# A change to a kernel

A Trainium2 kernel in Tile for eight cores. Each change is traced through the code before it is run; then its result is given, and at the end why.

## The reference

~~~python
import numpy as np
import jax
import jax.numpy as jnp
def _softmax(x, axis=-1):
    return jax.nn.softmax(x, axis=axis)
def _gelu(x):
    return jax.nn.gelu(x, approximate=True)
def _silu(x):
    return jax.nn.silu(x)
def _sigmoid(x):
    return jax.nn.sigmoid(x)
def _layernorm(x, axis=-1, eps=1e-05):
    m = jnp.mean(x, axis=axis, keepdims=True)
    v = jnp.var(x, axis=axis, keepdims=True)
    return (x - m) / jnp.sqrt(v + eps)
def _scatter_add(tgt, idx, src, axis=0):
    return tgt.at[idx].add(src)
def _segment_sum(src, seg, n):
    return jax.ops.segment_sum(src, seg, n)
kernel_name = 'mk_adaln_d1_jaxref_r8_79fd5a'
def setup_float32(seed: int=0):
    np.random.seed(seed)
    _w = jnp.asarray
    def _L0_attn_setup():
        import jax, jax.numpy as jnp
        import numpy as np
        B, S, E = (2, 256, 128)
        H, W_SIZE = (16, 128)
        D = E // H
        key = jax.random.key(0)
        ks = jax.random.split(key, 7)
        std = 1.0 / np.sqrt(E)
        return {'x': jax.random.normal(ks[0], (B, S, E), dtype=jnp.float32), 'Wq': jax.random.normal(ks[1], (E, E), dtype=jnp.float32) * std, 'bq': jax.random.normal(ks[2], (E,), dtype=jnp.float32) * std, 'Wk': jax.random.normal(ks[3], (E, E), dtype=jnp.float32) * std, 'bk': jax.random.normal(ks[4], (E,), dtype=jnp.float32) * std, 'Wv': jax.random.normal(ks[5], (E, E), dtype=jnp.float32) * std, 'bv': jax.random.normal(ks[6], (E,), dtype=jnp.float32) * std}
    _L0_attn_in = _L0_attn_setup()
    def _L0_ffn_setup():
        import jax, jax.numpy as jnp
        import numpy as np
        D_MODEL = 128
        N_EXPERTS = 8
        TOP_K = 2
        FFN_HIDDEN = 4 * D_MODEL
        key = jax.random.key(0)
        ks = jax.random.split(key, 6)
        def xavier(k, shape):
            fan_in, fan_out = (shape[-2], shape[-1])
            lim = jnp.sqrt(6.0 / (fan_in + fan_out))
            return jax.random.uniform(k, shape, jnp.float32, -lim, lim)
        x = jax.random.normal(ks[0], (4, 256, D_MODEL), jnp.float32)
        w_gate = xavier(ks[1], (N_EXPERTS, D_MODEL))
        W1 = xavier(ks[2], (N_EXPERTS, D_MODEL, FFN_HIDDEN))
        b1 = jnp.zeros((N_EXPERTS, FFN_HIDDEN), jnp.float32)
        W2 = xavier(ks[3], (N_EXPERTS, FFN_HIDDEN, D_MODEL))
        b2 = jnp.zeros((N_EXPERTS, D_MODEL), jnp.float32)
        return {'x': x, 'w_gate': w_gate, 'W1': W1, 'b1': b1, 'W2': W2, 'b2': b2}
    _L0_ffn_in = _L0_ffn_setup()
    _L0_c = _w((lambda *s: np.random.randn(*s).astype(np.float32) * 0.05)(32, 128))
    _L0_wmod = _w((lambda *s: np.random.randn(*s).astype(np.float32) * 0.05)(128, 6 * 128) * 128 ** (-0.5))
    _d = {'L0_attn_x': _L0_attn_in['x'], 'L0_attn_Wq': _L0_attn_in['Wq'], 'L0_attn_bq': _L0_attn_in['bq'], 'L0_attn_Wk': _L0_attn_in['Wk'], 'L0_attn_bk': _L0_attn_in['bk'], 'L0_attn_Wv': _L0_attn_in['Wv'], 'L0_attn_bv': _L0_attn_in['bv'], 'L0_ffn_w_gate': _L0_ffn_in['w_gate'], 'L0_ffn_W1': _L0_ffn_in['W1'], 'L0_ffn_b1': _L0_ffn_in['b1'], 'L0_ffn_W2': _L0_ffn_in['W2'], 'L0_ffn_b2': _L0_ffn_in['b2'], 'L0_c': _L0_c, 'L0_wmod': _L0_wmod}
    _x0 = _d['L0_attn_x']
    _d['L0_attn_x'] = jax.random.normal(jax.random.fold_in(jax.random.key(0), 1), (32, 256, 128), dtype=_x0.dtype)
    del _x0
    return _d
def reference_float32(L0_attn_x, L0_attn_Wq, L0_attn_bq, L0_attn_Wk, L0_attn_bk, L0_attn_Wv, L0_attn_bv, L0_ffn_w_gate, L0_ffn_W1, L0_ffn_b1, L0_ffn_W2, L0_ffn_b2, L0_c, L0_wmod):
    def _L0_attn_ref(x, Wq, bq, Wk, bk, Wv, bv):
        import jax, jax.numpy as jnp
        import numpy as np
        B, S, E = (2, 256, 128)
        H, W_SIZE = (16, 128)
        D = E // H
        b, s, e = x.shape
        scale = jnp.float32(D) ** (-0.5)
        q = (x @ Wq.T + bq).reshape(b, H, s, D)
        k = (x @ Wk.T + bk).reshape(b, H, s, D)
        v = (x @ Wv.T + bv).reshape(b, H, s, D)
        i = jnp.arange(s)[:, None]
        j = jnp.arange(s)[None, :]
        mask = (j >= i - W_SIZE) & (j < i + W_SIZE)
        qk = jnp.einsum('bhid,bhjd->bhij', q, k)
        scores = jnp.where(mask, qk, 0.0) * scale
        probs = jax.nn.softmax(scores, axis=-1)
        out = jnp.einsum('bhij,bhjd->bhid', probs, v)
        out = out.transpose(0, 2, 1, 3).reshape(b, s, e)
        return out
    def _L0_ffn_ref(x, w_gate, W1, b1, W2, b2):
        import jax, jax.numpy as jnp
        import numpy as np
        D_MODEL = 128
        N_EXPERTS = 8
        TOP_K = 2
        FFN_HIDDEN = 4 * D_MODEL
        B, S, D = x.shape
        flat_x = x.reshape(-1, D)
        gate = jax.nn.softmax(flat_x @ w_gate.T, axis=-1)
        topk_scores, topk_idx = jax.lax.top_k(gate, TOP_K)
        cw = (jax.nn.one_hot(topk_idx, N_EXPERTS, dtype=flat_x.dtype) * topk_scores[..., None]).sum(axis=1)
        h = jax.nn.gelu(jnp.einsum('td,edh->teh', flat_x, W1) + b1, approximate=False)
        y = jnp.einsum('teh,ehd->ted', h, W2) + b2
        out = jnp.einsum('ted,te->td', y, cw)
        return out.reshape(B, S, D)
    x = L0_attn_x
    mod = (_silu(L0_c) @ L0_wmod).reshape(L0_c.shape[0], 6, 1, -1)
    sa, ca, ga, sb, cb, gb = (mod[:, 0], mod[:, 1], mod[:, 2], mod[:, 3], mod[:, 4], mod[:, 5])
    ga = (2 * (ga >= 0) - 1) * jnp.maximum(jnp.abs(ga), 0.25)
    gb = (2 * (gb >= 0) - 1) * jnp.maximum(jnp.abs(gb), 0.25)
    h = _layernorm(x, axis=-1) * (1 + ca) + sa
    x = x + ga * _L0_attn_ref(h, L0_attn_Wq, L0_attn_bq, L0_attn_Wk, L0_attn_bk, L0_attn_Wv, L0_attn_bv)
    h = _layernorm(x, axis=-1) * (1 + cb) + sb
    x = x + gb * _L0_ffn_ref(h, L0_ffn_w_gate, L0_ffn_W1, L0_ffn_b1, L0_ffn_W2, L0_ffn_b2)
    return x
_drawn_inputs = setup_float32
def setup_float32(seed=0):
    import zlib
    import numpy as np
    out = dict(_drawn_inputs(seed))
    spreads = {'L0_ffn_b1': (0.0, 0.764), 'L0_ffn_b2': (0.0, 0.611)}
    factors = {'L0_attn_bq': 8.0, 'L0_attn_bk': 8.0, 'L0_attn_bv': 8.0}
    for name, (base, spread) in spreads.items():
        noise = np.random.default_rng([zlib.crc32(name.encode()), seed]).standard_normal(out[name].shape)
        drawn = base * np.exp(spread * noise) if base else spread * noise
        out[name] = jnp.asarray(drawn.astype(out[name].dtype))
    for name, factor in factors.items():
        out[name] = (out[name] * factor).astype(out[name].dtype)
    return out
def setup_inputs():
    return {k: jnp.asarray(v).astype(jnp.bfloat16) for k, v in setup_float32(0).items()}
def reference(**inputs):
    out = reference_float32(**{k: v.astype(jnp.float32) for k, v in inputs.items()})
    return jax.tree.map(lambda v: v.astype(jnp.bfloat16), out)
~~~

## The kernel

This version passes the check below. Lines that stand in the diff are not repeated here, as marked.

~~~python
import concourse.bass as bass
from concourse import mybir
from concourse.bass import MemoryType
F32 = mybir.dt.float32
BF16 = mybir.dt.bfloat16
I32 = mybir.dt.int32
ALU = mybir.AluOpType
ACTF = mybir.ActivationFunctionType
ENG = mybir.EngineType
AXX = mybir.AxisListType.X
NB = 4
S = 256
E = 128
H = 16
D = 8
NX = 8
HC = 4
SCALE = float(D) ** -0.5
LIMIT = 128
def input_shard_spec():
    shard = ("core_a", "core_b", "hbm")
    return {"L0_attn_x": (shard, None, None), "L0_c": (shard, None)}
def kernel(tc, ins, outs):
    nc = tc.nc
    x, out = ins["L0_attn_x"], outs[0]
    with (
        tc.sbuf_pool(name="const", bufs=1) as cp,
        tc.sbuf_pool(name="work", bufs=2) as wp,
        tc.sbuf_pool(name="probs", bufs=5) as pp,
        tc.sbuf_pool(name="gel", bufs=10) as gp,
        tc.psum_pool(name="ps_s", bufs=2) as ps_s,
        tc.psum_pool(name="ps_o", bufs=2) as ps_o,
        tc.psum_pool(name="ps_t", bufs=2) as ps_t,
    ):
        xn = cp.tile([128, 2, NB, E], BF16, name="xn")
        xr = cp.tile([128, NB, 2, E], BF16, name="xr")
        c_sb = cp.tile([NB, E], BF16, name="c_sb")
        wq_sb = cp.tile([128, 3, E], BF16, name="wq_sb")
        wmod_sb = cp.tile([128, 6, E], BF16, name="wmod_sb")
        w1_sb = cp.tile([128, NX, 512], BF16, name="w1_sb")
        w2_sb = cp.tile([128, NX * HC, E], BF16, name="w2_sb")
        b1_sb = cp.tile([NX * HC, 128], BF16, name="b1_sb")
        b2_sb = cp.tile([NX, E], BF16, name="b2_sb")
        wg_sb = cp.tile([NX, E], BF16, name="wg_sb")
        b16 = cp.tile([16, 3, D], BF16, name="b16")
        xv = x.rearrange("b (i p) e -> i p b e", p=128)
        nc.sync.dma_start(out=xn[:, 0], in_=xv[0])
        nc.scalar.dma_start(out=c_sb[:], in_=ins["L0_c"][:, :])
        nc.scalar.dma_start(out=wmod_sb[:], in_=ins["L0_wmod"].rearrange("k (n e) -> k n e", n=6))
        for i, n in ((1, "k"), (0, "q")):
            nc.sync.dma_start(out=wq_sb[:, i, :], in_=ins["L0_attn_W" + n][:, :])
        for i, n in ((1, "k"), (0, "q"), (2, "v")):
            nc.sync.dma_start(out=b16[:, i, :], in_=ins["L0_attn_b" + n].rearrange("(g d) -> g d", d=D))
        nc.sync.dma_start(out=wq_sb[:, 2, :], in_=ins["L0_attn_Wv"][:, :])
        nc.sync.dma_start(out=xn[:, 1], in_=xv[1])
        nc.sync.dma_start(out=xr[:], in_=x.rearrange("b (p r) e -> p b r e", r=2))
        nc.sync.dma_start(out=wg_sb[:], in_=ins["L0_ffn_w_gate"][:, :])
        nc.sync.dma_start(out=b1_sb[:], in_=ins["L0_ffn_b1"].rearrange("e (h p) -> (e h) p", p=128))
        nc.sync.dma_start(out=b2_sb[:], in_=ins["L0_ffn_b2"][:, :])
        nc.sync.dma_start(out=w1_sb[:], in_=ins["L0_ffn_W1"].rearrange("e d h -> d e h"))
        nc.sync.dma_start(out=w2_sb[:], in_=ins["L0_ffn_W2"].rearrange("e (h p) d -> p (e h) d", p=128))
        ident = cp.tile([128, 128], BF16, name="ident")
        nc.gpsimd.memset(ident[:], 0.0)
        nc.gpsimd.affine_select(out=ident[:], in_=ident[:], pattern=[[-1, 128]], compare_op=ALU.not_equal, fill=1.0, base=0, channel_multiplier=1)
        warm = cp.tile([128, 512], BF16, name="warm")
        nc.vector.memset(warm[:], 0.0)
        scr = cp.tile([128, 1], F32, name="scr")
        nc.scalar.activation(scr[:], warm[:, 0:1], ACTF.Exp)
        wpad = cp.tile([128, 3, 16, 32], BF16, name="wpad")
        nc.vector.memset(wpad[:], 0.0)
# ... lines 71 to 77 stand in the diff
        ones1 = cp.tile([128, 1], BF16, name="ones1")
        nc.vector.memset(ones1[:], 1.0)
        vT = cp.tile([128, S, H], BF16, name="vT")
        qT = cp.tile([128, S, H], BF16, name="qT")
        kT = cp.tile([128, S, H], BF16, name="kT")
        v_sb = cp.tile([128, NB, H, 2, 9], BF16, name="v_sb")
        m01 = cp.tile([128, 2, S], F32, name="m01")
        ms = tc.manual_schedule(engines={ENG.PE, ENG.Activation, ENG.DVE, ENG.Pool})
        ms.__enter__()
        def tps(dtype=F32, shape=(128, 512), name="t"):
            return ps_t.tile(list(shape), dtype, name=name, tag="t")
        def dummy(n, ap):
            for _ in range(n):
                nc.tensor.matmul(ap, warm[:, 0:128], warm[:], start=True, stop=True)
        warm_ps = ps_o.tile([128, 512], F32, name="warm_ps", tag="o")
        dummy(5, warm_ps[:])
        pc = tps(BF16, (128, 8), name="p_c")
        nc.tensor.transpose(pc[:, 0:NB], c_sb[:], ident[0:NB, 0:NB])
# ... lines 96 to 103 stand in the diff
            rs = wp.tile([128, n], F32, name="rs", tag="rs" + tag)
            for i, s in enumerate(srcs):
                nc.vector.bn_stats(st[:, i, :], s)
# ... lines 107 to 154 stand in the diff
                dst = hT[:, b, th * 128 : th * 128 + 128]
                if act:
# ... lines 157 to 168 stand in the diff
                for c in range(NB):
                    nc.tensor.matmul(p[32 * c : 32 * c + 32, gi, :], wpad[:, i, gh * 8 + gi, :], hT[:, c, tq * 64 : tq * 64 + 64], start=first, stop=first or gi == 7)
        def bias_mm(p, i, gh):
            for c in range(NB):
                nc.tensor.matmul(p[32 * c : 32 * c + 32].rearrange("p g t -> p (g t)"), bpad[:, i, c, :], e16[:, gh * 8 : gh * 8 + 8, :].rearrange("p g t -> p (g t)"), start=True, stop=False)
        def spread_out(p, i, tq, gh, eng):
            dst = QKV[i][:, tq * 64 : tq * 64 + 64, gh * 8 : gh * 8 + 8].rearrange("p t g -> p g t")
            if eng == "a":
                nc.scalar.copy(dst, p)
            else:
                nc.vector.tensor_tensor(dst, p, bsp[:, i, gh * 8 : gh * 8 + 8][:, :, None].to_broadcast([128, 8, 64]), ALU.add)
        def spread(i, tq, gh, eng="v"):
            p = tps(F32, (128, 8, 64), name="p_sp")
            if eng == "a":
                bias_mm(p, i, gh)
            spread_mm(p, i, tq, gh, eng != "a")
            spread_out(p[:], i, tq, gh, eng)
        def v_heads(tq):
            pv = tps(F32, (128, 256), name="p_v")
            for k in range(8):
                h, jb = tq * 4 + k // 2, k % 2
                nc.tensor.matmul(
                    pv[:, k * 32 : (k + 1) * 32],
                    vT[:, h * 16 + jb * 8 : h * 16 + jb * 8 + 8, :].rearrange("p t g -> p (t g)"),
                    ident[:].rearrange("p (c x) -> p c x", c=4)[:, :, 0:8],
                    start=True, stop=True,
                )
            nc.vector.tensor_copy(
                v_sb[:, :, tq * 4 : tq * 4 + 4, :, 0:8].rearrange("p c h j d -> p c (h j) d"),
                pv[:].rearrange("p (k c d) -> p c k d", c=4, d=8),
            )
        at = cp.tile([128, NB, 2, E], F32, name="at")
        recs = cp.tile([128, 2, 2, 2, 2, 8], F32, name="recs")
        x1 = cp.tile([128, NB, 2, E], F32, name="x1")
        h2T = cp.tile([128, NB, S], BF16, name="h2T")
        cw = cp.tile([128, NB, 2, NX], F32, name="cw")
        gates = cp.tile([128, 2, NB, E], F32, name="gates")
        qv = qT[:].rearrange("p t g -> p (t g)")
        kv = kT[:].rearrange("p t g -> p (t g)")
        one_reg = nc.gpsimd.to_reg(1.0)
        units = []
        for th in range(2):
            for pr in range(2):
                for h in range(th * 8, th * 8 + 8):
                    units.append((pr, th, h))
        st_ps, st_P, st_o, st_post = {}, {}, {}, []
        def emit_qk(u, warmer=False):
            pr, th, h = units[u]
# ... lines 217 to 230 stand in the diff
            P = pp.tile([128, 2, 2, S], BF16, name="P")
            st_P[u] = P
            nc.scalar.activation(P[:], st_ps.pop(u)[:], ACTF.Exp, scale=SCALE)
            nc.gpsimd.affine_select(out=P[:, :, 0, 128:256], in_=P[:, :, 0, 128:256], pattern=[[0, 2], [-1, 128]], compare_op=ALU.is_ge, fill=one_reg, base=0, channel_multiplier=1)
            nc.gpsimd.affine_select(out=P[:, :, 1, 0:128], in_=P[:, :, 1, 0:128], pattern=[[0, 2], [1, 128]], compare_op=ALU.is_gt, fill=one_reg, base=0, channel_multiplier=-1)
        def emit_pv(u):
            pr, th, h = units[u]
            hh = h % 8
            if hh == 0:
                st_o[(pr, th)] = ps_o.tile([128, 2, 2, 8, 9], F32, name="o_ps", tag="o")
            o = st_o[(pr, th)]
            P = st_P.pop(u)
            Pv = P[:].rearrange("p c j (i r) -> p c j r i", r=2)
            for ci in range(2):
                for r in range(2):
                    for jb in range(2):
                        nc.tensor.matmul(o[:, ci, r, hh, :], Pv[:, ci, jb, r, :], v_sb[:, pr * 2 + ci, h, jb, :], start=(jb == 0), stop=(jb == 1))
            if hh == 7:
                rec = recs[:, pr, th]
                nc.vector.reciprocal(rec, o[:, :, :, :, 8])
                cols = slice(th * 64, th * 64 + 64)
                for ci in range(2):
                    nc.vector.tensor_tensor(
                        at[:, pr * 2 + ci, :, cols].rearrange("p r (h d) -> p r h d", d=D),
                        o[:, ci, :, :, 0:8],
                        rec[:, ci][:, :, :, None].to_broadcast([128, 2, 8, D]), ALU.mult)
                residual(pr, cols)
        def residual(pr, cols):
            n = cols.stop - cols.start
            bs = slice(2 * pr, 2 * pr + 2)
            nc.vector.tensor_tensor(x1[:, bs, :, cols], at[:, bs, :, cols], gates[:, 0, bs, cols][:, :, None, :].to_broadcast([128, 2, 2, n]), ALU.mult)
            nc.vector.tensor_tensor(x1[:, bs, :, cols], x1[:, bs, :, cols], xr[:, bs, :, cols], ALU.add)
        def guard(dst):
            rv = recs[:].rearrange("p z a b c d -> p (z a b c d)")
            g1 = wp.tile([128, 128], F32, name="g1_")
            nc.vector.tensor_scalar(g1[:], rv, 1e-30, None, ALU.is_ge)
            g2 = wp.tile([128, 128], F32, name="g2_")
            nc.vector.scalar_tensor_tensor(g2[:], rv, 1e20, g1[:], ALU.is_le, ALU.mult)
            nc.vector.tensor_reduce(dst, g2[:], AXX, ALU.min)
        def safe_attention():
            with tc.For_i(0, H, 1) as h:
                qs = wp.tile([128, S], BF16, name="qs")
                nc.vector.tensor_copy(qs[:], qv[:, bass.ds(h * 256, 256)])
                ks = wp.tile([128, S], BF16, name="ks")
                nc.vector.tensor_copy(ks[:], kv[:, bass.ds(h * 256, 256)])
                vs = wp.tile([128, NB, 1, 2, 9], BF16, name="vs")
                nc.vector.tensor_copy(vs[:], v_sb[:, :, bass.ds(h, 1), :, :])
                for c in range(NB):
                    s = tps(F32, (128, 2, S), name="f_s")
                    for r in range(2):
                        nc.tensor.matmul(s[:, r, :], qs[32 * c : 32 * c + D, r::2], ks[32 * c : 32 * c + D, :], start=True, stop=True)
                    sm = wp.tile([128, 2, S], F32, name="f_sm")
                    nc.vector.tensor_tensor(sm[:], s[:], m01[:], ALU.mult)
                    nm = wp.tile([128, 2], F32, name="f_nm")
                    nc.vector.reduce_max(nm[:], sm[:], axis=AXX)
                    nc.vector.tensor_scalar(nm[:], nm[:], -SCALE, None, ALU.mult)
                    Pf = wp.tile([128, 2, S], BF16, name="f_P")
                    for r in range(2):
                        nc.scalar.activation(Pf[:, r, :], sm[:, r, :], ACTF.Exp, bias=nm[:, r : r + 1], scale=SCALE)
                    pt = tps(BF16, (128, 2, 2, 128), name="f_pt")
                    for r in range(2):
                        for jb in range(2):
                            nc.tensor.transpose(pt[:, r, jb, :], Pf[:, r, jb * 128 : jb * 128 + 128], ident[:])
                    PT = wp.tile([128, 2, 2, 128], BF16, name="f_PT")
                    nc.vector.tensor_copy(PT[:], pt[:])
                    po = tps(F32, (128, 2, 16), name="f_o")
                    for r in range(2):
                        for jb in range(2):
                            nc.tensor.matmul(po[:, r, 0:9], PT[:, r, jb, :], vs[:, c, 0, jb, :], start=(jb == 0), stop=(jb == 1))
                    fr = wp.tile([128, 2, 1], F32, name="f_r")
                    nc.vector.reciprocal(fr[:], po[:, :, 8:9])
                    nc.vector.tensor_tensor(at[:, c, :, bass.ds(h * 8, 8)], po[:, :, 0:8], fr[:].to_broadcast([128, 2, D]), ALU.mult)
# ... lines 303 to 316 stand in the diff
            pl = tps(F32, (128, 4, NX), name="p_l")
            for i, (c, r) in enumerate(tiles):
                nc.tensor.matmul(pl[:, i, :], h2T[:, c, r * 128 : (r + 1) * 128], wgT[:], start=True, stop=True)
            lg = wp.tile([128, 4, NX], F32, name="lg")
            nc.vector.tensor_copy(lg[:], pl[:])
            m8 = wp.tile([128, 4, 8], F32, name="m8")
            for i in range(4):
                nc.vector.max(m8[:, i, :], lg[:, i, :])
            sh4 = [128, 4, NX]
            df = wp.tile(sh4, F32, name="df")
            nc.vector.tensor_tensor(df[:], lg[:], m8[:, :, 0:1].to_broadcast(sh4), ALU.subtract)
            sel = wp.tile(sh4, F32, name="sel")
            nc.vector.tensor_tensor(sel[:], lg[:], m8[:, :, 1:2].to_broadcast(sh4), ALU.is_ge)
            yield
            tt = wp.tile(sh4, F32, name="tt")
            nc.scalar.activation(tt[:], df[:], ACTF.Tanh, scale=0.5)
            yield
            den = wp.tile(sh4, F32, name="den")
            nc.vector.tensor_scalar(den[:], tt[:], -1.0, 1.0, ALU.mult, ALU.add)
            nc.vector.reciprocal(den[:], den[:])
            ex = wp.tile(sh4, F32, name="ex")
            nc.vector.scalar_tensor_tensor(ex[:], tt[:], 1.0, den[:], ALU.add, ALU.mult)
            sm = wp.tile([128, 4, 1], F32, name="sm")
            nc.vector.reduce_sum(sm[:], ex[:], axis=AXX)
            nc.vector.reciprocal(sm[:], sm[:])
            nc.vector.tensor_tensor(ex[:], ex[:], sel[:], ALU.mult)
            nc.vector.tensor_tensor(cw[:, cs[0] : cs[1] + 1].rearrange("p a r e -> p (a r) e"), ex[:], sm[:].to_broadcast(sh4), ALU.mult)
            yield
        smal = cp.tile([128, 64], F32, name="smal")
        wgT = cp.tile([128, NX], BF16, name="wgT")
        b1T = smal[:, 0:32]
        def small_T():
            p = tps(BF16, (128, 64), name="p_sm")
            nc.tensor.transpose(p[:, 0:32], b1_sb[:], ident[0:32, 0:32])
            nc.tensor.transpose(p[:, 32:40], wg_sb[:], ident[0:NX, 0:NX])
            nc.vector.tensor_copy(smal[:, 0:40], p[:, 0:40])
            nc.vector.tensor_copy(wgT[:], smal[:, 32:40])
        def gate_rows():
            g2 = mod[:, 2::3, :]
            sg = cp.tile([128, 2, NB], F32, name="g_sg")
            nc.vector.tensor_scalar(sg[:], g2, 0.0, 0.5, ALU.is_ge, ALU.subtract)
            ab = cp.tile([128, 2, NB], F32, name="g_ab")
            nc.vector.tensor_tensor(ab[:], g2, sg[:], ALU.mult)
            gc = cp.tile([128, 2, NB], F32, name="g_c")
            nc.vector.tensor_scalar(ab[:], ab[:], 4.0, 0.5, ALU.mult, ALU.max)
            nc.vector.tensor_tensor(gc[:], ab[:], sg[:], ALU.mult)
            hi = cp.tile([128, 2, NB], BF16, name="g_hi")
            nc.vector.tensor_copy(hi[:], gc[:])
            lo = cp.tile([128, 2, NB], BF16, name="g_lo")
            nc.vector.tensor_tensor(lo[:], gc[:], hi[:], ALU.subtract)
            yield
            for i in range(2):
                for hb in range(2):
                    p = tps(F32, (128, 2, 128), name="p_gt")
                    for b in range(2):
                        for k, part in enumerate((hi, lo)):
                            nc.tensor.matmul(p[:, b, :], part[:, i, 2 * hb + b : 2 * hb + b + 1].to_broadcast([128, 128]), ident[:], start=(k == 0), stop=(k == 1))
                    nc.vector.tensor_copy(gates[:, i, 2 * hb : 2 * hb + 2], p[:])
                    yield
        vdone = set()
        def vh(tq):
# ... lines 378 to 424 stand in the diff
            for t in range(4):
                nc.tensor.transpose(pcw[0:NX, t * 128 : (t + 1) * 128], cwb[:, t, :], ident[:])
            cwT = wp.tile([NX, 512], BF16, name="cwT")
            nc.vector.tensor_copy(cwT[:], pcw[0:NX, :])
            yield
# ... lines 430 to 436 stand in the diff
            ph = ps_s.tile([128, 2, 512], F32, name="p_h", tag="s")
            phs[(half, e, hp)] = ph
            for k in range(2):
                hc = hp * 2 + k
                nc.tensor.matmul(ph[:, k, :], w1_sb[:, e, hc * 128 : (hc + 1) * 128], rhs, start=True, stop=True)
        def gelu(half, e, hp):
            ph = phs.pop((half, e, hp))
            for k in range(2):
                hc = hp * 2 + k
                g = gp.tile([128, 512], BF16, name="g")
                nc.scalar.activation(g[:], ph[:, k, :], ACTF.Gelu, bias=b1T[:, e * HC + hc : e * HC + hc + 1])
                gs_of.setdefault((half, e), []).append(g)
        def g2(half, e, part):
# ... lines 450 to 461 stand in the diff
                av = acc[:, 2 * bi : 2 * bi + 2, :]
                nc.vector.tensor_tensor(av, av, gates[:, 1, half * 2 + bi, :][:, None, :].to_broadcast([128, 2, E]), ALU.mult)
                nc.vector.tensor_tensor(obs[half][:, bi * 256 : bi * 256 + 256].rearrange("p (r e) -> p r e", r=2), av, x1[:, half * 2 + bi], ALU.add)
        ov = out.rearrange("(k h b) (p r) e -> h p k b r e", k=8, h=2, r=2)
        def gather(half):
            ev, iv = everys[half][:], obs[half][:]
            with tc.collective(replica_groups=[list(range(8))], shared_outs=[ev], sems=1) as cc:
                (recv,) = cc.sems
                cc.remote_dma_broadcast_einops(ev, iv, remote_sem=recv, repeat="R p f -> S p R f")
                cc.wait_inc(recv, 16, acquire=[ev])
            for b in range(2):
                nc.sync.dma_start(out=ov[half][:, :, b].rearrange("p k r e -> p k (r e)"), in_=everys[half][:, :, b * 256 : b * 256 + 256])
        pa = ps_s.tile([128, 2, 8, 64], F32, name="p_k0", tag="s")
        pb_ = ps_s.tile([128, 2, 8, 64], F32, name="p_q0", tag="s")
        for gh in range(2):
            bias_mm(pa[:, gh], 1, gh)
        for gh in range(2):
            spread_mm(pa[:, gh], 1, 0, gh, False)
            spread_out(pa[:, gh], 1, 0, gh, "a")
            spread_mm(pb_[:, gh], 0, 0, gh, True)
            spread_out(pb_[:, gh], 0, 0, gh, "v")
        spread(1, 1, 0, "a")
        emit_qk(0)
        NU = len(units)
# ... lines 486 to 512 stand in the diff
        g1(*halfsteps[0])
        pend = []
        for k, (half, e, hp) in enumerate(halfsteps):
# ... lines 516 to 532 stand in the diff
                nc.vector.tensor_reduce(ok8[:], everys[0][:, :, 4 * E], AXX, ALU.min)
                pg = tps(F32, (128, 8), name="p_g")
                nc.tensor.matmul(pg[0:1, 0:1], ok8[:], ones1[:], start=True, stop=True)
                fl = wp.tile([1, 1], I32, name="fl")
                nc.vector.tensor_copy(fl[:], pg[0:1, 0:1])
        g2(1, NX - 1, 0)
        g2(1, NX - 1, 1)
        finish_half(1)
        ms.__exit__(None, None, None)
        gather(1)
        good = nc.values_load(fl[:], min_val=0, max_val=128)
        with tc.If(good < LIMIT):
            safe_attention()
            for pr in range(2):
                residual(pr, slice(0, E))
# ... lines 548 to 555 stand in the diff
                        g1(half, e, hp)
# ... lines 557 to 561 stand in the diff
~~~

## The check

Each version is built for the chip and then run in the instruction-level simulator with its race detector on. The run must end, and the outputs must be finite and agree with the reference within bounds. A version can fail by a data race, a semaphore race, a deadlock, NaN or inf, wrong values, a read of memory that it has not written, or a refusal by the build. The simulator fills memory that was never written with NaN and refuses most reads of bytes that still belong to an earlier tile. Tile gives a tile its slot at its first write; tiles of one tag take their slots in the order in which the code first writes them, while other ready work may be reordered; a deadlock over slots is found when the kernel is built.

## Change 1, to the kernel above

~~~diff
--- before.py
+++ after.py
@@ -71,7 +71,7 @@
         bpad = cp.tile([16, 3, 4, 32], BF16, name="bpad")
         nc.vector.memset(bpad[:], 0.0)
         e16 = cp.tile([16, 16, 64], BF16, name="e16")
-        nc.gpsimd.memset(e16[:], 0.0)
+        nc.vector.memset(e16[:], 0.0)
         nc.gpsimd.affine_select(out=e16[:], in_=e16[:], pattern=[[-1, 16], [0, 64]], compare_op=ALU.not_equal, fill=1.0, base=0, channel_multiplier=1)
         half8 = cp.tile([128, 8], F32, name="half8")
         nc.vector.memset(half8[:], -0.5)
@@ -96,8 +96,7 @@
         th_ = cp.tile([128, NB], F32, name="th_")
         nc.scalar.activation(th_[:], pc[:, 0:NB], ACTF.Tanh, scale=0.5)
         silu2 = cp.tile([128, NB], BF16, name="silu2")
-        eps_st = {}
-        def ln_stats(srcs, tag):
+        def stats2(srcs, tag):
             n = len(srcs)
             st = wp.tile([128, n, 6], F32, name="st", tag="st" + tag)
             mv = wp.tile([128, n, 2], F32, name="mv", tag="mv" + tag)
@@ -107,48 +106,55 @@
             for i in range(n):
                 nc.vector.bn_aggr(mv[:, i, :], st[:, i, :])
             nc.vector.tensor_scalar(rs[:], mv[:, :, 1], 1e-5, None, ALU.add)
+            return mv, rs
+        def rsqrt(rs):
+            n = rs.shape[1]
             nc.gpsimd.tensor_tensor(rs[:], rs[:], half8[:, 0:n], ALU.pow)
-            return mv, rs
-        nc.gpsimd.memset(v_sb[:, :, :, :, 8:9], 1.0)
-        nc.gpsimd.memset(m01[:], 1.0)
-        nc.gpsimd.affine_select(out=m01[:], in_=m01[:], pattern=[[-1, 2], [1, S]], compare_op=ALU.is_ge, fill=0.0, base=128, channel_multiplier=-2)
-        nc.gpsimd.affine_select(out=m01[:], in_=m01[:], pattern=[[1, 2], [-1, S]], compare_op=ALU.is_gt, fill=0.0, base=128, channel_multiplier=2)
-        ln0 = [ln_stats([xn[:, 0, b, :] for b in (2 * k, 2 * k + 1)], "a%d" % k) for k in range(2)]
-        nc.vector.scalar_tensor_tensor(silu2[:], th_[:], 1.0, pc[:, 0:NB], ALU.add, ALU.mult)
+        def weight_T(i):
+            p = tps(BF16, (128, 128), name="p_w")
+            nc.tensor.transpose(p[:], wq_sb[:, i, :], ident[:])
+            return p
+        pk = weight_T(1)
+        nc.scalar.copy(wpad[:, 1, :, 0:D], pk[:].rearrange("p (g d) -> p g d", d=D))
+        pq = weight_T(0)
+        nc.scalar.copy(wpad[:, 0, :, 0:D], pq[:].rearrange("p (g d) -> p g d", d=D))
+        dummy(2, warm_ps[:])
+        ln0 = []
+        for k in range(2):
+            ln0.append(stats2([xn[:, 0, b, :] for b in (2 * k, 2 * k + 1)], "a%d" % k))
+            rsqrt(ln0[k][1])
+            if k == 0:
+                nc.vector.scalar_tensor_tensor(silu2[:], th_[:], 1.0, pc[:, 0:NB], ALU.add, ALU.mult)
         pm = tps(F32, (128, 6, NB), name="pm")
         for n in range(6):
             nc.tensor.matmul(pm[:, n, :], wmod_sb[:, n, :], silu2[:], start=True, stop=True)
         mod = cp.tile([128, 6, NB], F32, name="mod")
-        dummy(2, warm_ps[:])
         nc.vector.tensor_scalar(mod[:], pm[:], 0.5, None, ALU.mult)
         nc.vector.tensor_scalar(mod[:, 1::3, :], mod[:, 1::3, :], 1.0, None, ALU.add)
-        def weight_T(i):
-            p = tps(BF16, (128, 128), name="p_w")
-            nc.tensor.transpose(p[:], wq_sb[:, i, :], ident[:])
+        dummy(1, warm_ps[:])
+        bsp = cp.tile([128, 3, 16], F32, name="bsp")
+        def bias_setup():
+            nc.gpsimd.tensor_copy(bpad[:, :, :, 0:D], b16[:][:, :, None, :].to_broadcast([16, 3, 4, D]))
+            pbs = tps(F32, (128, 3, 16), name="p_bs")
+            for i in (1, 0, 2):
+                nc.tensor.matmul(pbs[:, i, :], bpad[:, i].rearrange("g c d -> g (c d)"), ident[0:16, 0:16], start=True, stop=True)
+            nc.vector.tensor_copy(bsp[:], pbs[:])
+        def late_consts():
+            nc.gpsimd.memset(v_sb[:, :, :, :, 8:9], 1.0)
+            nc.gpsimd.memset(m01[:], 1.0)
+            nc.gpsimd.affine_select(out=m01[:], in_=m01[:], pattern=[[-1, 2], [1, S]], compare_op=ALU.is_ge, fill=0.0, base=128, channel_multiplier=-2)
+            nc.gpsimd.affine_select(out=m01[:], in_=m01[:], pattern=[[1, 2], [-1, S]], compare_op=ALU.is_gt, fill=0.0, base=128, channel_multiplier=2)
+        hT = cp.tile([128, NB, S], BF16, name="hT")
+        def ln1_z(th, k, mv, rs):
+            z = wp.tile([128, 2, E], BF16, name="z1", tag="z1%d" % k)
+            for i in range(2):
+                nc.vector.tensor_scalar(z[:, i, :], xn[:, th, 2 * k + i, :], mv[:, i, 0:1], rs[:, i : i + 1], ALU.subtract, ALU.mult)
+            return z
+        def ln1_T(z):
+            p = tps(BF16, (128, 2, 128), name="p_z")
+            for i in range(2):
+                nc.tensor.transpose(p[:, i, :], z[:, i, :], ident[:])
             return p
-        dummy(2, warm_ps[:])
-        pk = weight_T(1)
-        nc.scalar.copy(wpad[:, 1, :, 0:D], pk[:].rearrange("p (g d) -> p g d", d=D))
-        pq = weight_T(0)
-        nc.scalar.copy(wpad[:, 0, :, 0:D], pq[:].rearrange("p (g d) -> p g d", d=D))
-        nc.gpsimd.tensor_copy(bpad[:, :, :, 0:D], b16[:][:, :, None, :].to_broadcast([16, 3, 4, D]))
-        pbs = tps(F32, (128, 3, 16), name="p_bs")
-        for i in (1, 0, 2):
-            nc.tensor.matmul(pbs[:, i, :], bpad[:, i].rearrange("g c d -> g (c d)"), ident[0:16, 0:16], start=True, stop=True)
-        bsp = cp.tile([128, 3, 16], F32, name="bsp")
-        nc.scalar.copy(bsp[:], pbs[:])
-        pvw = weight_T(2)
-        nc.scalar.copy(wpad[:, 2, :, 0:D], pvw[:].rearrange("p (g d) -> p g d", d=D))
-        dummy(2, warm_ps[:])
-        hT = cp.tile([128, NB, S], BF16, name="hT")
-        def ln1_apply(th, stats):
-            for k, (mv, rs) in enumerate(stats):
-                z = wp.tile([128, 2, E], BF16, name="z1", tag="z1%d" % k)
-                p = tps(BF16, (128, 2, 128), name="p_z")
-                for i in range(2):
-                    nc.vector.tensor_scalar(z[:, i, :], xn[:, th, 2 * k + i, :], mv[:, i, 0:1], rs[:, i : i + 1], ALU.subtract, ALU.mult)
-                    nc.tensor.transpose(p[:, i, :], z[:, i, :], ident[:])
-                yield p
         def ln1_evac(th, k, p, act):
             for i in range(2):
                 b = 2 * k + i
@@ -157,12 +163,11 @@
                     nc.scalar.activation(dst, p[:, i, :], ACTF.Identity, scale=mod[:, 1, b : b + 1], bias=mod[:, 0, b : b + 1])
                 else:
                     nc.vector.tensor_scalar(dst, p[:, i, :], mod[:, 1, b : b + 1], mod[:, 0, b : b + 1], ALU.mult, ALU.add)
-        pzs = []
-        for p in ln1_apply(0, ln0):
-            pzs.append(p)
-            dummy(1, warm_ps[:])
-        ln1_evac(0, 0, pzs[0], True)
-        ln1_evac(0, 1, pzs[1], False)
+        for k in range(2):
+            z = ln1_z(0, k, *ln0[k])
+            ln1_evac(0, k, ln1_T(z), k == 0)
+        bias_setup()
+        late_consts()
         QKV = (qT, kT, vT)
         def spread_mm(p, i, tq, gh, first):
             for gi in range(8):
@@ -217,14 +222,14 @@
             s = ps_s.tile([128, 2, 2, S], F32, name="s_ps", tag="s")
             st_ps[u] = s
             if warmer:
-                dummy(1, s[:, 0].rearrange("p a b -> p (a b)"))
+                nc.tensor.matmul(s[:, 0, 0, :], warm[:, 0:128], warm[:, 0:256], start=True, stop=True)
             for jb in range(2):
                 for ci in range(2):
                     c = pr * 2 + ci
                     nc.tensor.matmul(
                         s[:, ci, jb, :],
-                        kv[32 * c : 32 * c + D, h * 256 + jb * 128 : h * 256 + jb * 128 + 128],
-                        qv[32 * c : 32 * c + D, h * 256 : h * 256 + 256],
+                        kv[32 * c : 32 * c + 32, h * 256 + jb * 128 : h * 256 + jb * 128 + 128],
+                        qv[32 * c : 32 * c + 32, h * 256 : h * 256 + 256],
                         start=True, stop=True,
                     )
         def emit_exp(u):
@@ -303,14 +308,17 @@
         def post(pr):
             cs = (2 * pr, 2 * pr + 1)
             tiles = [(c, r) for c in cs for r in range(2)]
-            mv, rs = ln_stats([x1[:, c, r, :] for c, r in tiles], "b")
+            mv, rs = stats2([x1[:, c, r, :] for c, r in tiles], "b")
+            yield
+            rsqrt(rs)
             yield
             z = wp.tile([128, 4, E], BF16, name="z2", tag="z2")
-            p = tps(BF16, (128, 4, 128), name="p_z2")
             for i, (c, r) in enumerate(tiles):
                 nc.vector.tensor_scalar(z[:, i, :], x1[:, c, r, :], mv[:, i, 0:1], rs[:, i : i + 1], ALU.subtract, ALU.mult)
+            yield
+            p = tps(BF16, (128, 4, 128), name="p_z2")
+            for i in range(4):
                 nc.tensor.transpose(p[:, i, :], z[:, i, :], ident[:])
-            yield
             for i, c in enumerate(cs):
                 nc.vector.tensor_scalar(h2T[:, c, :], p[:, 2 * i : 2 * i + 2].rearrange("p a b -> p (a b)"), mod[:, 4, c : c + 1], mod[:, 3, c : c + 1], ALU.mult, ALU.add)
             yield
@@ -378,47 +386,50 @@
             v_heads(tq)
             vdone.add(tq)
         def ln_th1():
-            stats = [ln_stats([xn[:, 1, b, :] for b in (2 * k, 2 * k + 1)], "a%d" % k) for k in range(2)]
-            yield
-            ps = list(ln1_apply(1, stats))
+            stats = [stats2([xn[:, 1, b, :] for b in (2 * k, 2 * k + 1)], "a%d" % k) for k in range(2)]
+            yield
+            for _, rs in stats:
+                rsqrt(rs)
+            yield
+            zs = [ln1_z(1, k, *stats[k]) for k in range(2)]
             yield
             for k in range(2):
-                ln1_evac(1, k, ps[k], False)
-            yield
+                ln1_evac(1, k, ln1_T(zs[k]), False)
+            yield
+        def pair(i, tq):
+            def f():
+                for gh in range(2):
+                    spread(i, tq, gh)
+            return f
         l1, gr = ln_th1(), gate_rows()
         bg = {
-            0: [lambda: spread(2, 0, 0), lambda: spread(2, 0, 1)],
-            1: [lambda: vh(0), lambda: spread(1, 1, 1)],
-            2: [lambda: spread(0, 1, 0), lambda: spread(0, 1, 1)],
-            3: [lambda: spread(2, 1, 0)],
-            4: [lambda: spread(2, 1, 1)],
-            5: [lambda: vh(1), lambda: next(l1)],
-            6: [lambda: next(l1), lambda: next(gr)],
-            7: [lambda: next(l1), lambda: next(gr)],
-            8: [lambda: next(gr), small_T],
-            9: [lambda: spread(1, 2, 0)],
-            10: [lambda: spread(1, 2, 1)],
-            11: [lambda: spread(0, 2, 0)],
-            12: [lambda: spread(0, 2, 1)],
-            13: [lambda: spread(2, 2, 0)],
-            14: [lambda: spread(2, 2, 1)],
-            15: [lambda: vh(2), lambda: spread(1, 3, 0)],
-            16: [lambda: spread(1, 3, 1)],
-            17: [lambda: spread(0, 3, 0)],
-            18: [lambda: spread(0, 3, 1)],
-            19: [lambda: spread(2, 3, 0)],
-            20: [lambda: spread(2, 3, 1)],
-            21: [lambda: vh(3), lambda: next(gr)],
+            0: [pair(2, 0)],
+            1: [lambda: spread(1, 1, 1)],
+            2: [lambda: vh(0), pair(0, 1)],
+            4: [pair(2, 1), lambda: next(gr)],
+            5: [lambda: next(l1)],
+            6: [lambda: vh(1), lambda: next(l1), lambda: next(gr)],
+            7: [lambda: next(gr)],
+            8: [lambda: next(l1)],
+            9: [lambda: next(l1)],
+            10: [pair(1, 2)],
+            11: [pair(0, 2)],
+            12: [small_T],
+            13: [pair(2, 2)],
+            14: [pair(1, 3)],
+            15: [lambda: vh(2)],
+            16: [pair(0, 3)],
+            18: [pair(2, 3)],
+            20: [lambda: vh(3), lambda: next(gr)],
             22: [lambda: next(gr)],
         }
+        warm_slots = {1, 3, 5, 7, 8, 9, 12, 15, 17, 19, 20, 21, 22, 27, 28, 29, 30, 31}
         NC0 = 4 * E + 2
         obs = [cp.tile([128, NC0 if hf == 0 else 4 * E], BF16, name="ob%d" % hf) for hf in range(2)]
         everys = [cp.tile([128, 8, NC0 if hf == 0 else 4 * E], BF16, name="every%d" % hf) for hf in range(2)]
         nc.gpsimd.memset(obs[0][:, 4 * E : NC0], 1.0)
         accs, pys, gs_of, phs = {}, {}, {}, {}
         def ffn_bias(half):
-            acc = wp.tile([128, 4, E], F32, name="acc")
-            accs[half] = acc
             cwb = wp.tile([128, 4, NX], BF16, name="cwb")
             nc.vector.tensor_copy(cwb[:], cw[:, 2 * half : 2 * half + 2].rearrange("p a r e -> p (a r) e"))
             pcw = tps(BF16, (128, 512), name="p_cw")
@@ -430,7 +441,7 @@
             pb = tps(F32, (128, 4, E), name="p_b")
             for t in range(4):
                 nc.tensor.matmul(pb[:, t, :], cwT[:, t * 128 : (t + 1) * 128], b2_sb[:], start=True, stop=True)
-            nc.vector.tensor_copy(acc[:], pb[:])
+            nc.vector.tensor_tensor(accs[half][:], accs[half][:], pb[:], ALU.add)
             yield
         def g1(half, e, hp):
             rhs = h2T[:, 2 * half : 2 * half + 2, :].rearrange("p a b -> p (a b)")
@@ -450,12 +461,18 @@
             if part == 0:
                 pys[(half, e)] = ps_o.tile([128, 4, E], F32, name="p_y", tag="o")
             py, gs = pys[(half, e)], gs_of[(half, e)]
+            if e == 0 and part == 0:
+                accs[half] = wp.tile([128, 4, E], F32, name="acc")
             acc = accs[half]
             for t in (2 * part, 2 * part + 1):
                 for hc in range(HC):
                     nc.tensor.matmul(py[:, t, :], gs[hc][:, t * 128 : (t + 1) * 128], w2_sb[:, e * HC + hc, :], start=(hc == 0), stop=(hc == HC - 1))
             for t in (2 * part, 2 * part + 1):
-                nc.vector.scalar_tensor_tensor(acc[:, t, :], py[:, t, :], cw[:, 2 * half + t // 2, t % 2, e : e + 1], acc[:, t, :], ALU.mult, ALU.add)
+                wcol = cw[:, 2 * half + t // 2, t % 2, e : e + 1]
+                if e == 0:
+                    nc.vector.tensor_scalar(acc[:, t, :], py[:, t, :], wcol, None, ALU.mult)
+                else:
+                    nc.vector.scalar_tensor_tensor(acc[:, t, :], py[:, t, :], wcol, acc[:, t, :], ALU.mult, ALU.add)
         def finish_half(half):
             acc = accs[half]
             for bi in range(2):
@@ -486,27 +503,23 @@
         pvn = 0
         for u in range(NU):
             emit_exp(u)
-            if u == 3 or u == 15 or u == 19:
-                for f in bg.pop(u, ()):
-                    f()
             if u + 1 < NU:
-                emit_qk(u + 1, u > 22)
+                emit_qk(u + 1, u in warm_slots)
+            for f in bg.get(u, ()):
+                f()
+            lag = 1 if u in (24,) else 2
             n = 0
-            while n < 2 and pvn <= u - 2 and units[pvn][2] // 4 in vdone:
+            while n < 2 and pvn <= u - lag and units[pvn][2] // 4 in vdone:
                 emit_pv(pvn)
                 pvn += 1
                 n += 1
-            for f in bg.pop(u, ()):
-                f()
-            if pvn == 24 and not st_post:
-                st_post.append(post(0))
-            elif st_post:
+            if u >= 26:
+                if not st_post:
+                    st_post.append(post(0))
                 next(st_post[0], None)
         while pvn < NU:
             emit_pv(pvn)
             pvn += 1
-        for _ in st_post[0]:
-            pass
         guard(obs[0][:, 4 * E : 4 * E + 1])
         b0, b1, post1 = ffn_bias(0), ffn_bias(1), post(1)
         halfsteps = [(half, e, hp) for half in range(2) for e in range(NX) for hp in range(2)]
@@ -516,17 +529,19 @@
             gelu(half, e, hp)
             if k + 1 < len(halfsteps):
                 g1(*halfsteps[k + 1])
-            if k < 2:
-                next(b0)
+            if k < 3:
+                next(st_post[0], None)
             if k >= 2:
                 ph, pe, _ = halfsteps[k - 2]
                 g2(ph, pe, hp)
                 if pe == NX - 1 and hp == 1:
                     finish_half(ph)
                     gather(ph)
-            if 2 < k:
+            if 3 <= k:
+                next(b0, None)
+            if 3 <= k:
                 next(post1, None)
-            if 13 < k:
+            if 20 <= k:
                 next(b1, None)
             if k == 30:
                 ok8 = wp.tile([128, 1], BF16, name="ok8")
@@ -548,8 +563,6 @@
                 for _ in post(pr):
                     pass
             for half in range(2):
-                for _ in ffn_bias(half):
-                    pass
                 for e in range(NX):
                     gs_of.pop((half, e), None)
                     for hp in range(2):
@@ -557,5 +570,7 @@
                         gelu(half, e, hp)
                     for part in range(2):
                         g2(half, e, part)
+                for _ in ffn_bias(half):
+                    pass
                 finish_half(half)
                 gather(half)
~~~

### Trace

1. The hunks in order:
 - `e16` memset moves from Pool to DVE.
 - `ln_stats` splits into `stats2` (DVE) and `rsqrt` (Pool). The block from `weight_T` to `ln1_evac` is reordered. `bias_setup`, `late_consts`, `ln1_z` and `ln1_T` are new. Tag "t" slots change order.
 - The first LN drive is rewritten; `bias_setup()` and `late_consts()` follow it.
 - `emit_qk`: the warmer covers 256 columns, and the operands span 32 partitions instead of 8.
 - `post` gains yields, and `p_z2` is taken later.
 - `ln_th1`, `pair`, `bg` and `warm_slots` are rescheduled.
 - `ffn_bias` adds into `accs[half]`; `g2` creates `acc` at `e == 0`.
 - The unit loop, the half-step loop and the fallback are reordered.

2. `e16`: DVE writes it, then Pool's `affine_select` reads and writes it. Both are tile accesses, so a cross-engine semaphore is generated. Closed.

3. Slots of tag "t" (2): `pc` and `pk` take the two, and `pq` then needs one of them back. The last reader of `pc` is `nc.vector.scalar_tensor_tensor(silu2[:], th_[:], 1.0, pc[:, 0:NB], ...)`, which now comes after the transpose into `pq`. Does this make a cycle? PE may wait at `pq` for that DVE instruction. DVE needs before it the memsets, `bn_stats` of `xn[:, 0]` (a DMA) and `th_` from ACT, which was issued before the copies of `pk` and `pq`. None needs PE beyond the transpose into `pc`. `rsqrt(ln0[0][1])` is on Pool and is not waited for by the STT. The wait resolves. Next, `pm` and the two `p_z` tiles follow; each is read by an instruction that depends only on earlier work. `pbs` is read at once by DVE. No cycle.

4. Who writes `wpad` now? Three planes exist: `wpad = cp.tile([128, 3, 16, 32], ...)`, zeroed by `nc.vector.memset(wpad[:], 0.0)`.
 - Plane 1: `pk = weight_T(1)` with `nc.scalar.copy(wpad[:, 1, :, 0:D], ...)`.
 - Plane 0: `pq = weight_T(0)` with its copy.
 - Plane 2: the removed lines were `pvw = weight_T(2)` and `nc.scalar.copy(wpad[:, 2, :, 0:D], ...)`. Is there a replacement? `bias_setup` copies `bpad`, multiplies by the identity and writes `bsp`. `late_consts` writes `v_sb` ones and `m01`. `pair(i, tq)` calls only `spread`. `bg` holds `vh`, `pair`, `spread`, `next(l1)`, `next(gr)` and `small_T`. The start code writes `pa` and `pb_` with indices 1 and 0. The two loops after it have no weight transpose. Every omitted range of the kernel is marked as standing in the diff, so no unseen line can hold it.
 Plane 2 therefore stays at zero. It is written memory, so no NaN arises and no unwritten read.

5. The effect is followed. `pair(2, 0)` at u=0 runs `spread(2, 0, 0)`: `spread_mm` multiplies `wpad[:, 2, gh * 8 + gi, :]`, all zeros, by `hT`, giving PSUM zeros. `spread_out` adds `bsp[:, 2, ...]`, so `vT` holds only `bv`. The same happens at u=4, 13 and 18. `v_heads` copies this to `v_sb`, so attention averages bias values only: the term `h @ Wv.T` is absent for every token, head and batch. `wq_sb[:, 2, :]` is loaded and never read.
 How large? `Wv` has standard deviation 1/sqrt(128), so each missing entry is of order 1 before the softmax average. The average over 256 keys is uneven, because the scores have a spread above 1, and leaves perhaps a few tenths. `ga` has magnitude at least 0.25, so `x1` is off by several hundredths or more everywhere. The second LN, the top-2 routing and the experts then see shifted inputs, and some tokens may change expert. The bounds are not printed, but this is far above bf16 rounding of the attention path.

6. Does the guard rescue it? `guard` reads `recs`, the reciprocals of the row sums, which come from the ones column of `v_sb`, not from V. They are in range, so the fallback is not taken; and it would read the same `v_sb`.

7. `emit_qk` with 32 rows: rows 8..31 of each quadrant in `qT` and `kT`. `spread_mm` writes 32 partitions from `wpad`, whose columns 8..31 are zero. `bias_mm` writes 32 from `bpad`, also zero-padded, and `bsp` is made from the same padded columns. So those rows are written zeros and add nothing. PSUM: `s[:, ci, jb, :]` puts `ci` in its own bank (2 x 256 fp32 = 2 KiB), so the two row tiles of a pair use different banks. The full-array warmer shares bank 0 with the first product; the Trainium skill states that MATMULs start and complete in program order, and its collision measurement concerns different row tiles of one tiling mode. The product's `start=True` overwrites.

8. The unit schedule. `vh(0)` at u=2 follows `pair(2, 0)`; `emit_qk(4)` is emitted at u=3, after `spread(1, 1, 1)` (u=1) and `pair(0, 1)` (u=2). `l1` is advanced at 5, 6, 8 and 9, so `hT` of the second half precedes `pair(1, 2)` at 10. Unit 16 is issued at u=15 after 10 and 11; unit 20 at u=19 after 14 and 16. `vh(3)` at 20 precedes PV of unit 20 at u=22. With `lag` 1 at u=24, units 22 and 23 are both done, so `residual(0, ...)` precedes `post(0)` at u=26. `gr` is advanced at 4, 6, 7, 20, 22: five yields, and `gates[:, 0, 0:2]` at u=6 precedes its read at u=9.

9. `post` has seven yields. Six run at u=26..31, so `h2T` is ready for `g1`; the seventh at k=0 writes `cw` before `g2(0, 0, 0)` at k=2. `accs[0]` is made at k=2, with its last tiles at k=3 before `next(b0, None)`; the add runs at k=4. `accs[1]` is made at k=18, and `b1` starts at k=21 and adds at k=22. `finish_half` comes at k=17 and after the loop. The bias is added once. No fault here.

10. Weighing: the reordering holds for slots, first writes and semaphores. The certain fault, on every schedule, is plane 2 of `wpad`: zeroed, never given the transposed `Wv`, read by all `spread(2, ...)` calls. Nothing else found stops the run earlier. The forecast is a run that ends with finite outputs whose attention lacks the value projection, hence wrong values. The remaining doubt is whether the bounds are loose enough to admit it.

Verdict before the run: it gives wrong values (chance of passing: 5 in 100).

### Result

The version gave wrong values.

~~~text
AssertionError: relative error 4.937926e-02 > 2e-2
assert 0.0493792619736944 < 0.02
~~~

## Trying a fix

Step 4 found this fault: plane 2 of `wpad` never receives the transposed `Wv`, because the change removed `pvw` and its copy. The message's relative error 0.0494 against 0.02 is step 5's missing value projection. Restoring transpose and copy before `pair(2, 0)` supplies it.

~~~diff
--- before.py
+++ after.py
@@ -168,4 +168,6 @@
             ln1_evac(0, k, ln1_T(z), k == 0)
         bias_setup()
+        pvw = weight_T(2)
+        nc.scalar.copy(wpad[:, 2, :, 0:D], pvw[:].rearrange("p (g d) -> p g d", d=D))
         late_consts()
         QKV = (qT, kT, vT)
~~~

All `spread(2, ...)` calls now read a filled plane. `pvw` is one more tile of tag "t": it follows `pbs`, and the reads of the two `p_z` tiles and of `pbs` need only earlier work, so no cycle over two slots appears. `wpad` does not grow. The failing run already reached the comparison. The remaining risk is a second value error hidden below the first, which the schedule recounted from the code does not show. Chance of passing: 94 in 100.

The patched version passed the check.

The patched version passed, which confirms the lost value projection as the fault and shows that no second value error beyond the bounds was hidden below it; the patched version was not run on a chip. The patch cures the fault: two restored lines fill plane 2 before `pair(2, 0)`, and the rest of the change stays. They stand at their old place relative to the bias set-up, directly after the copy to `bsp`.

## Why change 1 failed

The reference defines `v` as `x @ Wv.T + bv`, so each of the three planes of `wpad` needs its transposed weight before a spread reads it. Before the change `pvw` and its copy supplied the third. The memset zeroes all of `wpad`, and only the padding is meant to stay zero; without the third copy plane 2 was still written memory, so only the values could show the fault. A chip would compute the same wrong result, because the missing weights are in the program itself.

The trace in hindsight. Step 4 decided it: it followed the planes of `wpad` and checked that no left-out range could hold another writer. Step 5 carried the zeros to `vT`, and step 6 rightly kept the fallback from rescuing the run. Recounted, these hold: five `gr` advances, four `l1` advances, seven yields in `post`, the first bias add at k=4, and `finish_half(0)` at k=17. Step 9 is off by one for the second half: the condition is `if 20 <= k`, so `b1` starts at k=20 and adds at k=21. That is still after the last tiles of `accs[1]` at k=19, so its conclusion stands. The size estimate in step 5 was a guess. The result settles the open doubt about the bounds: the error is about 2.5 times the limit. The patched version keeps the 32-row operands, the warmers and the new unit schedule, which supports the conclusions of steps 7 to 9 in the simulator only.

To carry over. When set-up code is reordered by deleting and re-adding lines, match every removed writer of a zero-filled buffer, plane by plane, to a new one: the memset hides a lost write from any unwritten-memory check.
